# A change to a kernel

A Trainium2 kernel in raw Bass. Each change is traced through the code before it is run; then its result is given, and at the end why.

## The inputs

From the reference program:

~~~python
kernel_name = 'mk_gnn_ffn_d1_gnn_r16_6a6ccc'
~~~

The reference program's inputs, by name, type and shape:

~~~text
x: float32 [3125, 768]
src: int32 [50000]
dst: int32 [50000]
L0_gnn_W0: float32 [768, 768]
L0_gnn_al0: float32 [12, 64]
L0_gnn_ar0: float32 [12, 64]
L0_gnn_b0: float32 [768]
L0_gnn_W1: float32 [768, 768]
L0_gnn_al1: float32 [12, 64]
L0_gnn_ar1: float32 [12, 64]
L0_gnn_b1: float32 [768]
L0_gnn_W2: float32 [768, 768]
L0_gnn_al2: float32 [1, 768]
L0_gnn_ar2: float32 [1, 768]
L0_gnn_b2: float32 [768]
L0_ffn_Wr: float32 [8, 768]
L0_ffn_Wi: float32 [8, 192, 768]
L0_ffn_bi: float32 [8, 192]
L0_ffn_Wo: float32 [8, 768, 192]
L0_ffn_bo: float32 [8, 768]
~~~

## The kernel

This version passes the check below. Parts that the changes do not touch are left out, as marked.

~~~python
from contextlib import ExitStack
import concourse.bass as bass
from concourse import mybir
F32 = mybir.dt.float32
F32R = mybir.dt.float32r
BF16 = mybir.dt.bfloat16
I32 = mybir.dt.int32
U32 = mybir.dt.uint32
U8 = mybir.dt.uint8
ALU = mybir.AluOpType
ACT = mybir.ActivationFunctionType
AX_X = mybir.AxisListType.X
P = 128
N, D = 3125, 768
NE = 50000
NB = -(-N // P)
# ... lines 17 to 19 left out
ET = -(-NE // P)
HEADS = (12, 12, 1)
HMAX = max(HEADS)
G = 5
# ... lines 24 to 30 stand in the diff
NG = V // G
NI = -(-NG // NBUF)
LAST_GROUPS = NG - (NI - 1) * NBUF
ROW = D + HMAX
# ... lines 35 to 39 left out
EX, FF = 8, 192
# ... lines 41 to 52 left out
class Chain:
    def __init__(self, eng, sem):
        self.eng, self.sem, self.base, self.turns = eng, sem, 0, 0
    def link(self, instruction):
        self.mark(instruction)
        self.follow()
    def mark(self, instruction):
        instruction.then_inc(self.sem, 1)
        self.base += 1
    def follow(self):
        self.eng.wait_ge(self.sem, self.base + self.turns)
    def enter(self, turn, per):
        self.start, self.per, self.turns = self.base, per, turn * per
# ... lines 66 to 78 left out
def gnn_ffn(nc, x, edges, gnn, ffn, out):
    with ExitStack() as ctx:
        def sb(name, shape, dt=F32):
            return ctx.enter_context(nc.sbuf_tensor(name, shape, dt))
        def sem(name):
            return ctx.enter_context(nc.semaphore(name))
# ... lines 85 to 88 left out
        turned_kept = nc.dram_tensor("turned_kept", (P, NG, G * P), BF16, kind="Internal").ap()
        mixed = [nc.dram_tensor(f"mixed{l}", (NPAD, D), F32, kind="Internal").ap() for l in range(3)]
        PS = ctx.enter_context(nc.psum_tensor("PS", [P, 8, 512], F32))
        with nc.sbuf_tensor("arena_h", [P, 2 * IN_ARENA * G * SLOT], BF16) as arena_h:
            pass
        arena = sb("arena", [P, IN_ARENA * G * SLOT])
        with nc.sbuf_tensor("W_rest_r", [P, 3, KC, D + 2 * HMAX], F32R) as W_rest_r:
            pass
        W = sb("W", [P, 3, KC, D + 2 * HMAX])
        with nc.sbuf_tensor("parts", [P, RING, 2, ROW], F32R) as parts:
            with nc.sbuf_tensor("S_weighted", [P, NBUF, G, P], F32) as S_weighted:
                pass
        with nc.sbuf_tensor("iota_i", [P, V], I32) as iota_i:
            pass
        with nc.sbuf_tensor("xT_rest", [P, 2, D], F32R) as xT_rest:
            with nc.sbuf_tensor("local_rows", [P, 4 * P], BF16) as local_rows:
                below = EX * 2 * 2 * HALF - KC * (D + 2 * HMAX) - 2 * D - 2 * P
                with nc.sbuf_tensor("below_W", [P, below], F32) as below_W:
                    with nc.sbuf_tensor("W_lead", [P, KC, D + 2 * HMAX], F32R) as W_lead:
# ... lines 108 to 118 left out
        token_i = sb("token_i", [P, NB], I32)
        token_of = sb("token_of", [P, NS], I32)
        target_of = sb("target_of", [P, NS], I32)
        gate_of = sb("gate_of", [P, NS])
        place_of = sb("place_of", [P, TOP, NB], I32)
        expert_at = sb("expert_at", [1, NS // 2, 4], I32)
# ... lines 125 to 127 left out
        zeros_h = sb("zeros_h", [P, 512], BF16)
        iota_row = sb("iota_row", [P, P])
        eps = sb("eps", [P, 2])
        src_k = sb("src_k", [P, V], I32)
# ... lines 132 to 138 stand in the diff
        ert = sb("ert", [P, NB, HMAX])
        erp = sb("erp", [P, NB * 3 * 2 * HMAX], BF16)
        gm = sb("gm", [P, HMAX])
        gmb = sb("gmb", [P, 2, HMAX])
        with nc.sbuf_tensor("place_first", [P, TOP, EARLY, P], BF16) as place_first:
            pass
        S = sb("S", [P, NBUF, G, P], F32R)
        with nc.sbuf_tensor("local_b", [P, NBUF, G * P], U8) as local_b:
            with nc.sbuf_tensor("ST_b", [P, NBUF, G * P], BF16) as ST_b:
                pass
        ST = sb("ST", [P, NBUF, G, P])
        with nc.sbuf_tensor("place_last", [P, TOP, NB - EARLY, P], BF16) as place_last:
            pass
        apart = sb("apart", [P, G, P])
        wt = sb("wt", [P, NBUF, G, HMAX])
        wu = sb("wu", [P, G, 2 * HMAX])
# ... lines 155 to 158 left out
        sums = sb("sums", [P, D])
# ... lines 160 to 169 left out
        s_rows_k = sem("s_rows_k"); s_rows_f = sem("s_rows_f"); s_turned = sem("s_turned"); s_tables = sem("s_tables")
# ... lines 171 to 183 left out
        s_leading = sem("s_leading"); s_rest = sem("s_rest"); s_ones = sem("s_ones")
        s_tick = sem("s_tick")
        s_z = [sem(f"s_z{j}") for j in range(U)]
        s_dl = sem("s_dl"); s_local = sem("s_local"); s_lb = [sem(f"s_lb{j}") for j in range(NBUF // 2)]
# ... lines 188 to 194 stand in the diff
        s_lg = sem("s_lg"); s_kept = [sem(f"s_kept{j}") for j in range(LN_OUT)]
        s_kept_x2 = [sem(f"s_kept_x2{j}") for j in range(LN_IN)]
        s_d = sem("s_d"); s_e = sem("s_e"); s_pairs = sem("s_pairs"); s_ranks = sem("s_ranks")
# ... lines 198 to 203 left out
        s_dve = sem("s_dve"); s_acts = sem("s_acts"); s_pool = sem("s_pool"); s_den = sem("s_den"); s_tick_act = sem("s_tick_act"); s_tick_dve = sem("s_tick_dve")
        flat_PS = PS[:, :, :].rearrange("p b n -> p (b n)")
        AHEAD = U
        def sweep_nodes(eng, stages, chain=None, per=0, count=NB, rolled=True, start=0):
            def steps(i, ts):
# ... lines 209 to 212 left out
            if not rolled:
                steps(None, range(-max(lead for _, lead in stages), count - min(lead for _, lead in stages)))
                return
            steps(None, range(start - max(lead for _, lead in stages), 2))
            trips = (count - 4) // 2
            with eng.Fori(1, 1 + trips) as i:
                if chain:
                    chain.enter(i - 1, per)
                steps(i, (0, 1))
            if chain:
                chain.leave(trips)
            steps(None, range(2 + 2 * trips, count - min(lead for _, lead in stages)))
        def free_again(eng, b, sem, l):
            if b.reuse:
                eng.wait_ge(sem, b.n + (NB * l - 1))
        def W_low(l, k):
            return W_rest_r[:, l, k, 0:z_width(l)]
        def turned_banks(l, q):
            return flat_banks(2 * ((q + l) % 2))
        def z_width(l):
            return D + 2 * HEADS[l]
        def flat_banks(b):
            return PS[:, b:b + 2, :].rearrange("p b n -> p (b n)")
        def sum_width(l):
            return D + max(HEADS[l], 2)
# ... lines 238 to 250 left out
        def edge_heads(l, jj, n=1):
            return group_rows(l, jj)[:, :, D:D + n * HEADS[l]]
        def group_bank(jj):
# ... lines 254 to 259 stand in the diff
            return group_bank(jj)[:, 2 * P:2 * P + G * HEADS[l]].rearrange("p (g h) -> p g h", g=G)
        def split_before(l):
            left_out = [sum(at >= LAST_GROUPS * G for at in x) for x in SPLIT[:l]]
            return NI * sum(len(x) for x in SPLIT[:l]) - sum(left_out)
        def uses(jj):
            return NI if jj < LAST_GROUPS else NI - 1
# ... lines 266 to 269 left out
        def bk_f():
            return prep(V, V)
        def entered():
            return prep(2 * V, V)[0:NB - 1]
        def rows_f():
            return prep(3 * V, 4 * 2 * P)
        def tile_ends():
            return gate[:, 48:56].bitcast(I32)
# ... lines 278 to 283 left out
        def held_sums(b):
            return flat_W[:, bass.ds((b % HELD) * D + W_REST, D)]
# ... lines 286 to 296 left out
        def ln_banks(b):
            return flat_banks(2 * ((b + 1) % 2))
# ... lines 299 to 352 left out
        def _(sp):
# ... lines 354 to 374 left out
            def copy_x(b):
                sp.dma_start(out[bass.ds(b.row0(), b.rows), :], x[bass.ds(b.row0(), b.rows), :]).then_inc(s_base, 16)
            for l in range(3):
                if l:
                    sp.wait_ge(s_agg, V * l + AHEAD - 2 * G)
# ... lines 380 to 395 left out
                def keep_turned(g):
                    groups, jj = min(2, NG - g), g % NBUF
                    sp.wait_ge(s_ST, g + groups)
                    sp.dma_start(turned_kept[:, g:g + groups, :], ST_b[:, jj:jj + groups, :]).then_inc(s_kept_ST[jj // 2], 16)
                if l == 1:
                    for j in range(NBUF // 2):
                        sp.wait_ge(s_kept_ST[j], 16 * len(range(2 * j, NG, NBUF)))
                for g in range(0, NG, 2):
                    groups = min(2, NG - g)
                    used = max(0, g + groups - NBUF)
                    jj = g % NBUF
                    if l:
                        sp.wait_ge(s_er, NG * l + used)
                        sp.dma_start(ST_b[:, jj:jj + groups, :], turned_kept[:, g:g + groups, :]).then_inc(s_lb[jj // 2], 16)
# ... lines 410 to 412 left out
                    sp.dma_start(local_b[:, jj:jj + groups, :].rearrange("p g e -> p (g e)"),
                                 local[g * G:(g + groups) * G, :].rearrange("g e -> (g e)").partition_broadcast(P)
                                 ).then_inc(s_lb[jj // 2], 16)
# ... lines 416 to 433 left out
            sp.wait_ge(s_agg, V * 3 + AHEAD - 2 * G)
            for b in range(early):
                load_sums(b)
            sp.wait_ge(s_agg, V * 3 + AHEAD - G)
# ... lines 438 to 454 left out
        def _(pool):
# ... lines 456 to 475 left out
            pool.sem_inc(s_tick)
            for c in range(4):
                n = min(P, V - c * P)
                nc.gpsimd.indirect_dma_start(ek[0:n, c * 2 * P:(c + 1) * 2 * P], None, edges[:, :],
                                             bass.IndirectOffsetOnAxis(tki[0:n, c:c + 1], 0)).then_inc(s_rows_k, 16)
            def store(l):
                def run(b):
# ... lines 483 to 485 left out
                    pool.sem_inc(s_tick)
                    nc.gpsimd.dma_start(table[l][bass.ds(b.row0(), P), 0:table_width(l)],
                                        zr(b.q, table_width(l))).then_inc(s_stored[b.q], 16)
                    if l == 1:
                        nc.gpsimd.dma_start(out[bass.ds(b.row0(), P), :], last_bias[:, :], accum_op=ALU.add).then_inc(s_bias_added, 16)
                    if l == 2:
                        nc.gpsimd.dma_start(out[bass.ds(b.row0(), P), :], zr(b.q, D), accum_op=ALU.add).then_inc(s_x_kept[b.q], 16)
                return run
            def keep_rows(b):
                pool.wait_ge(s_turnable, b + 1)
                pool.sem_inc(s_tick)
# ... lines 497 to 502 left out
            def add_to_tokens(n):
# ... lines 504 to 512 left out
                pool.sem_inc(s_tick)
                nc.gpsimd.indirect_dma_start(out[:, :], bass.IndirectOffsetOnAxis(
                    target_of[:, n:n + 1].bitcast(U32), 0), zr(n % 2, D), None, compute_op=ALU.add).then_inc(s_added[n % 2], 16)
            for l in range(3):
# ... lines 517 to 528 left out
                pool.sem_inc(s_tick)
                for k in range(V):
                    pool.wait_ge(s_agg, V * l + k + 1)
# ... lines 532 to 534 left out
                    nc.gpsimd.indirect_dma_start(
                        edge_row(l, k % U)[:, 0:table_width(l)], None, table[l][:, :],
                        bass.IndirectOffsetOnAxis(src_k[:, k:k + 1].bitcast(U32), 0)).then_inc(s_z[k % U], 16)
# ... lines 538 to 550 left out
        def _(act):
# ... lines 552 to 564 left out
            def make_xT(l, banks):
                def xt(b):
                    act.wait_ge(s_xTp, b.n + (NB * l + 1))
                    free_again(act, b, s_zp, l)
                    nc.scalar.activation(xT_lead(b.q), banks(b.q)[:, 0:D], ACT.Copy).then_inc(s_xT, 1)
# ... lines 570 to 583 left out
            def lead_of_W(l, ks):
                if l:
                    act.wait_ge(s_waug, KC + l)
                for k in ks:
                    if l == 0:
                        act.wait_ge(s_waug, k + 1)
                    nc.scalar.activation(W_lead[:, k, 0:z_width(l)], W[:, l, k, 0:z_width(l)], ACT.Copy).then_inc(s_W_lead, 1)
            def node_sweep(l):
                xt = make_xT(l, lambda q: turned_banks(l, q))
                finish_rows = make_finish(l)
                def copy_z(b):
# ... lines 595 to 600 left out
                    nc.scalar.activation(zr(b.q, z_width(l)), flat_banks(4 + 2 * b.q)[:, 0:z_width(l)],
                                         ACT.Copy).then_inc(s_zr, 1)
# ... lines 603 to 609 left out
            def edge_sweep(l):
                H = HEADS[l]
                def leading(g, i, jj):
                    for j in range(G):
# ... lines 614 to 618 left out
                        if H > 1:
                            act.wait_ge(s_msg, g * G + (V * l + j + 1))
                        else:
                            act.wait_ge(s_exp, g + (NG * l + 1))
                        act.wait_ge(s_agg, U * i + (V * l + at + 1))
                        if H > 1:
                            nc.scalar.activation(parts[:, n, 0, 0:D + H], row[:, 0:D + H], ACT.Copy).then_inc(s_leading, 1)
                        else:
                            weight = row[:, D:D + 1]
                            nc.scalar.activation(parts[:, n, 0, D:D + 2], weight.broadcast_to([P, 2]), ACT.Copy)
                            nc.scalar.activation(parts[:, n, 0, 0:D], row[:, 0:D], ACT.Copy,
                                                 scale=weight).then_inc(s_leading, 1)
                def close_blocks(g):
                    lo, hi = nc.values_load_multi_w_load_instructions(
                        b_g[0:1, bass.ds(g, 1), 0:2].rearrange("o g j -> o (g j)"),
                        engines=[mybir.EngineType.Activation], min_val=0, max_val=NB,
                        skip_runtime_bounds_check_because="b(k) is a sum of NB - 1 comparisons")[1]
                    with act.If(lo < hi):
                        with act.Fori(lo, hi) as b:
                            close(b)
                def close(b):
                    end = act.value_load(ends[0:1, bass.ds(b, 1)], min_val=0, max_val=V)
                    odd = (b + l) % 2
                    at = flat_PS[:, bass.ds(odd * 1024, 1024)].rearrange("p (c n) -> p c n", c=2)
                    total = HALF + max(H, 2)
                    act.wait_ge(s_agg, end + (V * l + AHEAD))
                    act.sem_inc(s_tick_act)
                    nc.scalar.activation(den[:, :, :].rearrange("p b h -> p (b h)")[:, bass.ds(b * H, H)],
                                         at[:, 1, total - H:total], ACT.Copy).then_inc(s_den, 1)
                    act.wait_ge(s_sums_st, b * 16 + 16 * (NB * l + 1))
                    act.sem_inc(s_tick_act)
                    home = held_sums(b) if l == 2 else sums[:, :]
                    nc.scalar.activation(home.rearrange("p (c n) -> p c n", c=2), at[:, :, 0:HALF], ACT.Copy).then_inc(s_sums, 1)
                    act.wait_ge(s_sums, b + (NB * l + 1))
# ... lines 653 to 659 stand in the diff
                    if H > 1:
                        nc.scalar.activation(weights_of(l, jj), wt[:, jj, :, 0:H], ACT.Exp)
                    nc.scalar.activation(edge_heads(l, jj), wt[:, jj, :, 0:H], ACT.Exp).then_inc(s_exp, 1)
                def one_hots(g, jj):
                    act.wait_ge(s_agg, G * g + (V * l + AHEAD - (NBUF - 1) * G))
                    if l or not isinstance(g, int) or g:
                        act.wait_ge(s_S, g + NG * l)
                    for j in range(G):
                        o = nc.scalar.activation(apart[:, j, :], iota_row[:, :], ACT.Abs, scale=-1.0,
                                                 bias=dst_k[:, bass.ds(g * G + j, 1)])
                    o.then_inc(s_apart, 1)
                    act.wait_ge(s_apart, g + (NG * sum(h > 1 for h in HEADS[:l]) + 1))
                    nc.scalar.activation(S[:, jj, :, :], apart[:, :, :], ACT.Relu, scale=-1.0,
                                         bias=ones[:, 0:1]).then_inc(s_S, 1)
                def body(i, last, first=False):
                    groups = LAST_GROUPS if last else NBUF
                    for jj in range(groups):
                        g = NBUF * i + jj
                        leading(g, i, jj)
                        if not (last and jj == groups - 1):
                            weights(g + 1, (jj + 1) % NBUF)
                        if jj or not first:
                            close_blocks(g - 1)
                        if H > 1 and (not last or jj + 2 < groups):
                            one_hots(g + 2, (jj + 2) % NBUF)
# ... lines 685 to 689 left out
                body(0, False, first=True)
                with act.Fori(1, NI - 1) as i:
                    body(i, False)
                body(NI - 1, True)
                if l < 2:
                    make_finish(l + 1)(Block(0))
                close_blocks(NG - 1)
                if l < 2:
                    act.wait_ge(s_agg, V * (l + 1) + AHEAD)
# ... lines 699 to 715 left out
            def turned_rows(b):
# ... lines 717 to 719 left out
                nc.scalar.activation(ln_xT(b), ln_banks(b)[:, 0:D], ACT.Copy).then_inc(s_xT, 1)
            def logits_rows(b):
# ... lines 722 to 724 left out
                nc.scalar.activation(logits_turned(b), ln_banks(b)[0:EX, 7 * P:8 * P], ACT.Copy).then_inc(s_lgT_rows, 1)
# ... lines 726 to 737 left out
            for j in range(TOP):
                act.wait_ge(s_slotted, j + 1)
                nc.scalar.activation(numbers()[:, 1, j], at_slot()[:, j], ACT.Copy,
# ... lines 741 to 744 left out
            def copy_xT(b):
                act.wait_ge(s_xgTp, b.n + 1)
                if b.reuse:
                    act.wait_ge(s_up, b.n - 1)
                nc.scalar.activation(token_xT(b.q), flat_banks(0)[:, 0:D], ACT.Copy).then_inc(s_xgT, 1)
            sweep_nodes(act, [(gelu, 0), (copy_xT, 1)], count=NS)
# ... lines 751 to 757 stand in the diff
            pe.wait_ge(s_prep, 1)
            nc.tensor.matmul(PS[:, 0, 0:NB - 1], ones[:, :], tiles_below(), start=True, stop=True)
            nc.tensor.matmul(PS[0:NB - 1, 1, 4:5], tiles_below(), ones[:, 0:1], start=True, stop=True).then_inc(s_cnt, 1)
            pe.wait_ge(s_prep, 2)
            nc.tensor.matmul(PS[:, 4, 0:V], ones[0:NB - 1, :], entered(), start=True, stop=True)
            for c in range(4):
                n = min(P, V - c * P)
                last = nc.tensor.matmul(PS[0:n, 1, c:c + 1], entered()[:, c * P:c * P + n], ones[0:NB - 1, 0:1],
                                        start=True, stop=True)
            last.then_inc(s_tk, 1)
            pe.wait_ge(s_rows_f, 1)
            for j in range(2):
                for c in range(4):
                    n = min(P, V - c * P)
                    last = nc.tensor.transpose(PS[:, 2 + j, c * P:c * P + n],
                                               rows_f()[0:n, (2 * c + j) * P:(2 * c + j + 1) * P], ident[0:n, 0:n])
            last.then_inc(s_turned, 1)
            def turn_rows(l, banks):
                def turn(b):
# ... lines 777 to 783 stand in the diff
                    o.then_inc(s_xTp, 1)
                return turn
            def node_sweep(l):
# ... lines 787 to 809 left out
                H = HEADS[l]
# ... lines 811 to 813 left out
                pe.wait_ge(s_diag, l + 1)
                nc.tensor.matmul(PS[:, 7, P:P + H], ones[0:H, :], gmb[0:H, 0, 0:H], start=True, stop=True).then_inc(s_gmB, 1)
            def edge_sweep(l):
# ... lines 817 to 841 stand in the diff
                        pe.wait_ge(s_rest, len(SPLIT[l]) * i + (n + 1 + split_before(l)))
                        onehot = S[:, jj, j, :]
                        rows = [parts[:, n, part, :] for part in range(2)]
                    else:
# ... lines 846 to 882 stand in the diff
            def turn(b):
                pe.wait_ge(s_turnable, b + 1)
                if b >= 2:
# ... lines 886 to 890 left out
            def logits(b):
# ... lines 892 to 899 left out
            def ranks(b0, b1, part):
                pe.wait_ge(s_pairs, part)
# ... lines 902 to 905 left out
            for b in range(NB + 4):
                if 2 <= b <= NB + 1:
                    logits(b - 2)
# ... lines 909 to 915 stand in the diff
                    turn(b)
                if b == NB - 3:
                    ranks(0, EARLY, 1)
# ... lines 919 to 939 left out
            def turn_tokens(b):
# ... lines 941 to 943 left out
                for k in range(KC):
                    o = nc.tensor.transpose(flat_banks(0)[:, k * P:(k + 1) * P], token_rows(b.n)[:, k * P:(k + 1) * P],
                                            ident[:, :])
                o.then_inc(s_xgTp, 1)
            def up(b):
                if b.q == 0:
                    experts[:] = nc.values_load_multi_w_load_instructions(
                        expert_at[0:1, bass.ds(b.turn, 1), 0:3].rearrange("o s j -> o (s j)"),
                        engines=[mybir.EngineType.PE], min_val=0, max_val=EX - 1,
# ... lines 953 to 958 left out
                for k in range(KC):
                    o = nc.tensor.matmul(to, token_xT(b.q)[:, k * P:(k + 1) * P], WiT[:, k, bass.ds(e * FF, FF)],
                                         start=(k == 0), stop=(k == KC - 1))
                o.then_inc(s_up, 1)
            def down(b):
# ... lines 964 to 966 left out
                flat = WoT[:, :, :, :, :].rearrange("p e c j d -> p (e c j d)")
# ... lines 968 to 988 left out
        def _(dve):
            dc = Chain(dve, s_dve)
            link = dc.link
            dve.wait_ge(s_const, 12)
            def augment(l, k, j):
                H = HEADS[l]
                link(nc.vector.tensor_tensor(product, W[:, l, k, 0:D], vectors(l, j), ALU.mult))
                link(nc.vector.tensor_reduce(W[:, l, k, D + j * H:D + (j + 1) * H],
                                             product.rearrange("p (h d) -> p h d", h=H), AX_X, ALU.add))
            product = x2(0)
            def augment_first(ks):
                for k in ks:
                    for j in range(2):
                        augment(0, k, j)
                    dve.sem_inc(s_waug, 1)
            tail = V - 3 * P
            enter, enter_at, visit = gate[:, 8:8 + NB - 1], gate[0:NB - 1, 80:81], gate[:, 84:88]
# ... lines 1006 to 1008 left out
            link(nc.vector.tensor_scalar(enter, iota_f()[:, 0:NB - 1], float(P), float(P), ALU.mult, ALU.add))
            link(nc.vector.tensor_scalar(visit, iota_row[:, 0:4], float(P), own[:, 0:1], ALU.mult, ALU.add))
            link(nc.vector.tensor_scalar(late, visit[0:tail, 3:4], float(VISITS), 1000.0 * P, ALU.is_ge, ALU.mult))
# ... lines 1012 to 1014 left out
            below = rows_f()[:, 0:(NB - 1) * 4].rearrange("p (b c) -> p b c", c=4)
            link(nc.vector.tensor_tensor(below, ends_f.unsqueeze(1).broadcast_to([P, NB - 1, 4]),
                                         enter.unsqueeze(2).broadcast_to([P, NB - 1, 4]), ALU.is_lt))
            nc.vector.tensor_reduce(tiles_below(), below, AX_X, ALU.add).then_inc(s_prep, 1)
# ... lines 1019 to 1022 left out
            link(nc.vector.scalar_tensor_tensor(out=enter, in0=iota_f()[:, 0:NB - 1], scalar=1.0, in1=PS[:, 0, 0:NB - 1],
# ... lines 1024 to 1029 left out
            link(nc.vector.tensor_tensor(tile[:, 0:3], visit[:, 0:3], PS[:, 1, 0:3], ALU.subtract))
            link(nc.vector.tensor_tensor(tile[0:tail, 3:4], visit[0:tail, 3:4], PS[0:tail, 1, 3:4], ALU.subtract))
            nc.vector.tensor_scalar(gate[:, 0:3].bitcast(U32), tile[:, 0:3], float(ET - 1), None, ALU.min).then_inc(s_tki, 1)
            nc.vector.tensor_scalar(gate[0:tail, 3:4].bitcast(U32), tile[0:tail, 3:4], float(ET - 1), None, ALU.min).then_inc(s_tki, 1)
            link(nc.vector.tensor_scalar(base[:, 0:3], PS[:, 1, 0:3], float(P), None, ALU.mult))
            link(nc.vector.scalar_tensor_tensor(out=base[0:tail, 3:4], in0=PS[0:tail, 1, 3:4], scalar=float(P), in1=late,
                                                op0=ALU.mult, op1=ALU.add))
            link(nc.vector.tensor_copy(bk_f(), PS[:, 4, 0:V]))
            link(nc.vector.tensor_copy(b_k[0:1, 0:V], bk_f()[0:1, :]))
            link(nc.vector.memset(b_k[0:1, V:V + 1], NB))
            starts = b_k[0:1, 0:V].rearrange("o (g j) -> o g j", j=G)
# ... lines 1041 to 1048 stand in the diff
            dve.wait_ge(s_rows_k, 16 * 4)
            three = 3 * 2 * P
            link(nc.vector.tensor_copy(rows_f()[:, 0:three], rows_f()[:, 0:three].bitcast(I32)))
            link(nc.vector.tensor_copy(rows_f()[0:tail, three:], rows_f()[0:tail, three:].bitcast(I32)))
            dve.sem_inc(s_rows_f, 1)
            augment_first((5,))
            for c in range(4):
                n = min(P, V - c * P)
                link(nc.vector.tensor_scalar(local_rows[0:n, c * P:(c + 1) * P], rows_f()[0:n, (2 * c + 1) * P:(2 * c + 2) * P],
                                             base[0:n, c:c + 1], -1.0, ALU.subtract, ALU.max))
# ... lines 1059 to 1061 left out
            def tables():
                dve.wait_ge(s_turned, 1)
                link(nc.vector.tensor_copy(src_k[:, :], PS[:, 2, 0:V]))
                link(nc.vector.scalar_tensor_tensor(out=dst_k[:, :], in0=bk_f(), scalar=-float(P), in1=PS[:, 3, 0:V],
                                                    op0=ALU.mult, op1=ALU.add))
                if V > VISITS:
                    link(nc.vector.memset(dst_k[:, VISITS:V], NO_NODE))
                dve.sem_inc(s_tables, 1)
            W_parts = [(l, k, j) for l in (1, 2) for k in range(KC) for j in range(2)]
            def augment_next(b):
# ... lines 1072 to 1075 left out
                if W_parts:
                    l, k, j = W_parts.pop(0)
                    augment(l, k, j)
                    if (k, j) == (KC - 1, 1):
                        dve.sem_inc(s_waug, 1)
            def in_ready(b, l):
                per = (1, 2, 2)[l]
                uses = NB // 2 + 1 - b.q
                dve.wait_ge(s_in[b.q], 16 * per * b.turn + 16 * (per + uses * sum((1, 2, 2)[:l])))
            def moments(b, rows):
# ... lines 1086 to 1088 left out
                dve.sem_inc(s_tick_dve)
# ... lines 1090 to 1097 left out
            def denominators(l, first=0, last=NB):
                some = den_flat(l)[:, first * HEADS[l]:last * HEADS[l]]
                dve.wait_ge(s_den, NB * l + last)
                link(nc.vector.tensor_scalar(some, some, 1.0e-37, None, ALU.max))
                link(nc.vector.reciprocal(some, some))
            def divided(b, u, l):
                H = HEADS[l]
# ... lines 1105 to 1107 left out
            def rest_of_W(l, ks, done):
                for n, k in enumerate(ks):
                    dve.wait_ge(s_W_lead, KC * l + done + n + 1)
                    nc.vector.tensor_tensor(W_low(l, k), W[:, l, k, 0:z_width(l)], f32(W_lead[:, k, 0:z_width(l)]),
                                            ALU.subtract).then_inc(s_W_rest, 1)
            def node_sweep(l):
                H = HEADS[l]
# ... lines 1115 to 1124 left out
                def finish(b):
# ... lines 1126 to 1133 left out
                    dve.sem_inc(s_rows, 1)
                    dve.sem_inc(s_in_used, 1)
                def end(b):
                    dve.wait_ge(s_zr, b.n + (NB * l + 1))
                    el, er = zr(b.q, D + H)[:, D:D + H], zr(b.q, D + 2 * H)[:, D + H:D + 2 * H]
# ... lines 1139 to 1142 left out
                    dve.sem_inc(s_tab, 1)
                def rest_of_rows(b):
                    dve.wait_ge(s_xT, b.n + (NB * l + 1))
                    nc.vector.tensor_tensor(xT_rest[:, b.q, :], turned_banks(l, b.q)[:, 0:D], f32(xT_lead(b.q)),
                                            ALU.subtract).then_inc(s_xT_rest, 1)
# ... lines 1148 to 1150 left out
                else:
# ... lines 1152 to 1156 left out
                    dve.wait_ge(s_agg, V * l + AHEAD - G)
# ... lines 1158 to 1168 left out
                else:
                    stages = [(finish, 1), (end, -1), (begin, 2), (rest_of_rows, 1)]
                    sweep_nodes(dve, stages, dc, 2 * (4 + (2 if H > 1 else 1)), start=2)
                dve.wait_ge(s_gmT, l + 1)
                link(nc.vector.tensor_reduce(gmb[0:H, 1, 0:1], PS[0:H, 7, 0:P], AX_X, ALU.max))
                nc.vector.tensor_scalar(gmb[0:H, 0, 0:H], ident[0:H, 0:H], gmb[0:H, 1, 0:1], None,
                                        ALU.mult).then_inc(s_diag, 1)
# ... lines 1176 to 1180 left out
                if H > 1:
                    link(nc.vector.tensor_reduce(shift[:, :], PS[:, 7, P:P + H], AX_X, ALU.max))
                    link(nc.vector.tensor_scalar(shift[:, :], shift[:, :], 0.0, None, ALU.max))
                    link(nc.vector.tensor_tensor(first, ert3, highest, ALU.add))
                    link(nc.vector.scalar_tensor_tensor(out=first, in0=first, scalar=SLOPE, in1=first, op0=ALU.mult, op1=ALU.max))
                    link(nc.vector.tensor_scalar(first, first, -1.0, shift[:, 0:1], ALU.mult, ALU.add))
                    link(nc.vector.scalar_tensor_tensor(out=second, in0=ert3, scalar=SLOPE, in1=first, op0=ALU.mult, op1=ALU.add))
                    link(nc.vector.tensor_tensor(first, ert3, first, ALU.add))
                else:
                    link(nc.vector.tensor_copy(first, ert3))
                    link(nc.vector.tensor_tensor(ert3, ert3, highest, ALU.add))
                    link(nc.vector.scalar_tensor_tensor(out=second, in0=ert3, scalar=SLOPE, in1=ert3, op0=ALU.mult, op1=ALU.max))
                part = [erp[:, 0:NB * 6 * H].rearrange("p (b j h) -> p b j h", b=NB, j=3)[:, :, j, :] for j in range(3)]
                link(nc.vector.tensor_copy(part[0], e3))
                link(nc.vector.tensor_tensor(e3, e3, part[0], ALU.subtract))
                link(nc.vector.tensor_copy(part[1], e3))
                nc.vector.tensor_tensor(part[2], e3, part[1], ALU.subtract).then_inc(s_erm, 1)
            def edge_sweep(l):
                H = HEADS[l]
                def turned(g, i, jj):
                    dve.wait_ge(s_lb[jj // 2], 16 * i + 16)
                    if not isinstance(i, int) or i:
                        dve.wait_ge(s_kept_ST[jj // 2], 16 * i)
                    nc.vector.tensor_scalar(ST_b[:, jj, :], local_b[:, jj, :], own_code[:, 0:1], None,
                                            ALU.is_equal).then_inc(s_ST, 1)
# ... lines 1206 to 1222 stand in the diff
                    def both_logits():
                        dve.wait_ge(s_er, g + (NG * l + 1))
                        for j in range(jj * G, (jj + 1) * G):
                            dve.wait_ge(s_z[j], 16 * i + 16 * (uses(jj) * l + 1))
                        dc.mark(nc.vector.scalar_tensor_tensor(out=wu[:, :, 0:2 * H], in0=edge_heads(l, jj, 2), scalar=shift[:, 0:1],
                                                               in1=er, op0=ALU.subtract, op1=ALU.add))
                    def higher():
                        dc.follow()
# ... lines 1231 to 1237 stand in the diff
                    if H > 1:
                        z = row[:, 0:D].rearrange("p (h d) -> p h d", h=H)
                        a = weights_of(l, jj)[:, j, :].unsqueeze(2).broadcast_to([P, H, D // H])
                        nc.vector.tensor_tensor(z, z, a, ALU.mult).then_inc(s_msg, 1)
                    elif at in SPLIT[l]:
                        nc.vector.tensor_scalar(S[:, jj, j, :], columns(jj), dst_k[:, bass.ds(g * G + j, 1)], None,
                                                ALU.is_equal).then_inc(s_msg, 1)
                        rest(g, i, jj, j)
                    else:
                        nc.vector.tensor_scalar(S_weighted[:, jj, j, :], columns(jj), dst_k[:, bass.ds(g * G + j, 1)],
                                                row[:, D:D + 1], ALU.is_equal, ALU.mult).then_inc(s_msg, 1)
                def rest(g, i, jj, j):
# ... lines 1250 to 1253 left out
                    high, low = (parts[:, n, part, :] for part in range(2))
                    if H > 1:
                        nc.vector.tensor_tensor(low[:, 0:D + H], row[:, 0:D + H], f32(high[:, 0:D + H]), ALU.subtract).then_inc(s_rest, 1)
                    else:
                        weight = row[:, D:D + 1]
                        nc.vector.tensor_tensor(low[:, D:D + 2], weight.broadcast_to([P, 2]), f32(high[:, D:D + 2]), ALU.subtract)
                        nc.vector.scalar_tensor_tensor(out=low[:, 0:D], in0=row[:, 0:D], scalar=weight,
                                                       in1=f32(high[:, 0:D]), op0=ALU.mult, op1=ALU.subtract).then_inc(s_rest, 1)
                def weigh(g, i, jj, steps, turn_next):
                    dve.wait_ge(s_exp, g + (NG * l + 1))
                    if H == 1:
                        dve.wait_ge(s_agg, G * g + (V * l + G))
                    for j in range(G):
                        message(g, i, jj, j)
                        if H > 1 and j >= 2 and jj * G + j - 2 in SPLIT[l]:
# ... lines 1269 to 1278 stand in the diff
                        more = jj + 1 < left
                        steps = exponents(g + 1, i + (jj + 1) // NBUF, (jj + 1) % NBUF) if more else None
                        weigh(g, i, jj, steps, left > NBUF + jj)
                if H == 1:
                    for jj in range(NBUF):
                        o = nc.vector.tensor_copy(columns(jj), iota_row[:, :])
                    dc.link(o)
                    dve.sem_inc(s_columns)
                for jj in range(NBUF if l == 0 else 0):
# ... lines 1288 to 1290 left out
                if H == 1:
# ... lines 1292 to 1295 left out
                    dc.link(o)
                for step in exponents(0, 0, 0):
                    step()
                if H == 1:
                    for q in range(2):
                        dve.wait_ge(s_x_kept[q], 16 * (NB // 2 + 1 - q))
                    for jj in range(2, NBUF):
                        o = nc.vector.memset(group_rows(l, jj)[:, :, D + 1:D + 2], 1.0)
# ... lines 1304 to 1310 stand in the diff
                body(NI - 1, LAST_GROUPS)
            for l in range(3):
                node_sweep(l)
                edge_sweep(l)
            def bound(b):
# ... lines 1316 to 1318 left out
                nc.vector.scalar_tensor_tensor(out=st[:, 14:15], in0=st[:, 12:13], scalar=-1.0, in1=st[:, 15:16],
                                               op0=ALU.mult, op1=ALU.mult).then_inc(s_bound, 1)
            def summed(b):
# ... lines 1322 to 1325 left out
                nc.vector.scalar_tensor_tensor(out=u, in0=u, scalar=den_flat(2)[:, b:b + 1], in1=ln_kept(b),
                                               op0=ALU.mult, op1=ALU.add).then_inc(s_summed, 1)
# ... lines 1328 to 1340 left out
            def constants():
                link(ts(rising, iota_row[:, 0:EX], -1.0, float(EX), ALU.mult, ALU.add))
                link(ts(real, own[:, 0:1], float(LAST), None, ALU.is_lt))
# ... lines 1344 to 1346 left out
                link(ts(spare, iota_row[:, 0:NS], 0.0, own[:, 0:1], ALU.mult, ALU.add))
                link(ts(spare, spare, float(NPAD), None, ALU.add))
                odd_spare = spare.rearrange("p (i s) -> p i s", s=2)[:, :, 1]
                link(ts(odd_spare, odd_spare, float(P), None, ALU.add))
                link(ts(routing("spare_number"), spare, 1.0, None, ALU.add))
            def choose(b0, b1, choices):
# ... lines 1353 to 1376 left out
                if b1 == NB:
                    last = one[:, :, n - 1, :]
# ... lines 1379 to 1381 left out
            def places_of_pairs(b0, b1, part):
# ... lines 1383 to 1385 left out
                dve.wait_ge(s_ranks, part)
# ... lines 1387 to 1398 left out
            def places_in_slots(b0, b1):
# ... lines 1400 to 1411 left out
                if b1 == NB:
                    last = place[:, :, b1 - b0 - 1:b1 - b0]
# ... lines 1414 to 1435 left out
            dve.sem_inc(s_d, 1)
# ... lines 1437 to 1458 left out
            for j in range(TOP):
# ... lines 1460 to 1462 left out
                tt(numbers()[:, 0, j], at_slot()[:, j], iota_row[:, 0:NB].unsqueeze(2).broadcast_to(shape),
                   ALU.mult).then_inc(s_onehots, 1)
                one_hot_places(EARLY, NB, place_last, j)
                dve.sem_inc(s_late_places, 1)
# ... lines 1467 to 1498 left out
            for j in range(TOP):
                shape = [P, 3, NB, NS]
                tt(at_gate()[:, :, j], at_slot()[:, j].unsqueeze(1).broadcast_to(shape),
                   gates_bank[:, :, j].unsqueeze(3).broadcast_to(shape), ALU.mult).then_inc(s_gated, 1)
# ... lines 1503 to 1509 left out
            def copy_y(b):
# ... lines 1511 to 1515 left out
                nc.vector.tensor_scalar(zr(b.q, D).rearrange("p (c d) -> p c d", c=2),
                                        PS[:, 4 + 2 * b.q:6 + 2 * b.q, 0:HALF], gate_of[:, bass.ds(b.n, 1)], None,
                                        ALU.mult).then_inc(s_y, 1)
# ... lines 1519 to 1524 left out
            def add_bias(b):
                if b.q == 0:
                    owners[:] = nc.values_load_multi_w_load_instructions(
                        expert_at[0:1, bass.ds(b.turn, 1), 1:3].rearrange("o s j -> o (s j)"),
                        engines=[mybir.EngineType.DVE], min_val=0, max_val=EX - 1,
# ... lines 1530 to 1570 left out
~~~

## The check

Each version is built for the chip and then run in the instruction-level simulator with its race detector on. The run must end, and the outputs must be finite and agree with the reference within bounds. A version can fail by a data race, a semaphore race, a deadlock, NaN or inf, wrong values, a read of memory that it has not written, or a refusal by the build. The simulator fills memory that was never written with NaN and refuses most reads of bytes that still belong to an earlier tile.

## Change 1, to the kernel above

~~~diff
--- before.py
+++ after.py
@@ -24,7 +24,9 @@
 NBUF = 4
 IN_ARENA = 3
 ER_LEAD = 3
-LOW = 256
+WAIT_BITS = 255
+EVEN_BANK, ODD_BANK = 1024, 2048
+LATER = 4096
 U = G * NBUF
 VISITS = ET + NB - 1
 V = -(-VISITS // G) * G
@@ -132,7 +134,7 @@
         dst_k = sb("dst_k", [P, V])
         b_k = sb("b_k", [1, V + 1], I32)
         b_g = sb("b_g", [1, NG, 4], U8)
-        b_of = sb("b_of", [1, NG + ER_LEAD, 8], I32)
+        b_of = sb("b_of", [1, NG, 8], I32)
         ends = sb("ends", [1, NB], I32)
         turns = sb("turns", [1, NS], U8)
         erm = sb("erm", [P, NB, 2 * HMAX])
@@ -188,7 +190,7 @@
         s_kept_ST = [sem(f"s_kept_ST{j}") for j in range(NBUF // 2)]
         s_columns = sem("s_columns")
         s_S = sem("s_S"); s_apart = sem("s_apart"); s_ST = sem("s_ST"); s_er = sem("s_er"); s_pre = sem("s_pre")
-        s_exp = sem("s_exp"); s_msg = sem("s_msg"); s_agg = sem("s_agg"); s_acc_free = sem("s_acc_free")
+        s_exp = sem("s_exp"); s_msg = sem("s_msg"); s_agg = sem("s_agg"); s_acc_free = [sem(f"s_acc_free{l}") for l in range(3)]
         s_sums = sem("s_sums"); s_sums_st = sem("s_sums_st")
         s_router = sem("s_router"); s_summed = sem("s_summed"); s_turnable = sem("s_turnable")
         s_ln_in = [sem(f"s_ln_in{j}") for j in range(LN_IN)]; s_bound = sem("s_bound")
@@ -254,6 +256,8 @@
             return PS[:, 4 + jj, :]
         def er_of(l, jj):
             return group_bank(jj)[:, 0:G * 2 * HEADS[l]].rearrange("p (g h) -> p g h", g=G)
+        def er_parts(jj):
+            return group_bank(jj)[:, 0:G * 6].rearrange("p (g h) -> p g h", g=G)
         def columns(jj):
             return group_bank(jj)[:, P:2 * P]
         def weights_of(l, jj):
@@ -653,7 +657,7 @@
                     act.wait_ge(s_den, b + (NB * l + 1))
                     act.sem_inc(s_tick_act)
                     nc.scalar.activation(at[:, :, 0:total], zeros[:, :].unsqueeze(2).broadcast_to([P, 2, total]),
-                                         ACT.Copy).then_inc(s_acc_free, 1)
+                                         ACT.Copy).then_inc(s_acc_free[l], 1)
                     act.dma_start(mixed[l][bass.ds(b * P, P), :], home).then_inc(s_sums_st, 16)
                 def weights(g, jj):
                     act.wait_ge(s_pre, g + (NG * l + 1))
@@ -751,7 +755,8 @@
         @block.tensor
         def _(pe):
             pe.sem_inc(s_agg, AHEAD)
-            pe.sem_inc(s_acc_free, 2)
+            for l in range(3):
+                pe.sem_inc(s_acc_free[l], 2)
             pe.sem_inc(s_sums_st, 16)
             pe.sem_inc(s_y, 2)
             pe.wait_ge(s_const, 12)
@@ -777,7 +782,7 @@
                     pe.wait_ge(s_rows, b.n + (NB * l + 1))
                     free_again(pe, b, s_xT_rest, l)
                     if l and b.fixed and b.n < 2:
-                        pe.wait_ge(s_acc_free, NB * l + 1 + b.n)
+                        pe.wait_ge(s_acc_free[l - 1], NB + 1 + b.n)
                     for k in range(KC):
                         o = nc.tensor.transpose(banks(b.q)[:, k * P:(k + 1) * P], xr(b.q)[:, k * P:(k + 1) * P],
                                                 ident[:, :])
@@ -817,25 +822,38 @@
                 H = HEADS[l]
                 for bank in range(4):
                     nc.tensor.matmul(PS[:, bank, :], zeros_h[:, 0:P], zeros_h[:, :], start=True, stop=True)
-                def blocks_of(g):
+                def words_of(g):
                     return nc.values_load_multi_w_load_instructions(
-                        b_of[0:1, bass.ds(g, 1), 0:G].rearrange("o i j -> o (i j)"), engines=[mybir.EngineType.PE],
-                        min_val=0, max_val=NB - 1,
+                        b_of[0:1, g:g + 1, 0:G].rearrange("o i j -> o (i j)"), engines=[mybir.EngineType.PE],
+                        min_val=0, max_val=LATER * NB,
                         skip_runtime_bounds_check_because="b(k) is a sum of NB - 1 comparisons")[1]
-                def er_of_edges(lap, g, jj, j, b):
+                def bank_of(word):
+                    bank = word & EVEN_BANK if l % 2 == 0 else (word & ODD_BANK) >> 1
+                    return bank.with_bounds(min_val=0, max_val=1024)
+                def later(word):
+                    return (word >> 12).with_bounds(min_val=0, max_val=NB - 1)
+                def er_of_edges(g, j, b):
+                    jj = g % NBUF
                     if j == 0 and l == 0:
                         pe.wait_ge(s_ST, g + 1)
                     if j == 0 and l:
-                        pe.wait_ge(s_lb[jj // 2], 16 * lap + 16 * (uses(jj - jj % 2) * l + 1))
-                    for part in range(3):
+                        pe.wait_ge(s_lb[jj // 2], 16 * (g // NBUF) + 16 * (uses(jj - jj % 2) * l + 1))
+                    if H == 1:
+                        o = nc.tensor.matmul(er_parts(jj)[:, j, :], ST_b[:, jj, j * P:(j + 1) * P],
+                                             erp[:, bass.ds(b * 6, 6)], start=True, stop=True)
+                    for part in range(3 if H > 1 else 0):
                         o = nc.tensor.matmul(er_of(l, jj)[:, j, :], ST_b[:, jj, j * P:(j + 1) * P],
                                              erp[:, bass.ds(b * (6 * H) + part * 2 * H, 2 * H)],
                                              start=(part == 0), stop=(part == 2))
                     if j == G - 1:
                         o.then_inc(s_er, 1)
-                def add_up(g, i, jj, j, b):
+                def add_up(g, j, word):
+                    i, jj = g // NBUF, g % NBUF
                     at = jj * G + j
-                    odd = (b + l) % 2
+                    bank = bank_of(word)
+                    if H > 1 and j == 0:
+                        pe.wait_ge(s_S, g + (NG * l + 1))
+                    pe.wait_ge(s_acc_free[l], word & WAIT_BITS)
                     flat = PS[:, :, :].rearrange("p b n -> p (b n)")
                     if at in SPLIT[l]:
                         n = SPLIT[l].index(at)
@@ -846,37 +864,27 @@
                         pe.wait_ge(s_msg, g * G + (V * l + j + 1))
                         onehot = f32(S[:, jj, j, :]) if H > 1 else S_weighted[:, jj, j, :]
                         rows = [edge_row(l, at)]
-                    pe.wait_ge(s_acc_free, (b & (LOW - 1)) + (NB * l + 1))
-                    if H > 1 and j == 0:
-                        pe.wait_ge(s_S, g + (NG * l + 1))
                     for c, n in ((0, HALF), (1, sum_width(l) - HALF)):
                         for row in rows:
-                            o = nc.tensor.matmul(flat[:, bass.ds(odd * 1024 + 512 * c, n)], onehot,
+                            o = nc.tensor.matmul(flat[:, bass.ds(bank + 512 * c, n)], onehot,
                                                  row[:, c * HALF:c * HALF + n], start=False, stop=True, skip_group_check=True)
                     o.then_inc(s_agg, 1)
-                def body(i, last):
-                    groups = LAST_GROUPS if last else NBUF
-                    for jj in range(groups):
-                        g = NBUF * i + jj
-                        ahead = not last or jj + ER_LEAD < groups
-                        now = blocks_of(g)
-                        for j in range(G):
-                            add_up(g, i, jj, j, now[j])
-                            if j == 0 and ahead:
-                                later = blocks_of(g + ER_LEAD)
-                            if j in (1, 3) and ahead:
-                                for n in ((0, 1), (2, 3, 4))[j // 2]:
-                                    er_of_edges(i + (jj + ER_LEAD) // NBUF, g + ER_LEAD, (jj + ER_LEAD) % NBUF, n, later[n])
+                def sums(g):
+                    words = words_of(g)
+                    for j in range(G):
+                        add_up(g, j, words[j])
+                        if j in (1, 3) and g + ER_LEAD < NG:
+                            for n in ((0, 1), (2, 3, 4))[j // 2]:
+                                er_of_edges(g + ER_LEAD, n, later(words[n]))
                 pe.wait_ge(s_erm, l + 1)
                 if H == 1:
                     pe.wait_ge(s_columns, 1)
                 for g in range(ER_LEAD):
-                    now = blocks_of(g)
+                    words = words_of(g)
                     for j in range(G):
-                        er_of_edges(0, g, g, j, now[j])
-                with pe.Fori(0, NI - 1) as i:
-                    body(i, False)
-                body(NI - 1, True)
+                        er_of_edges(g, j, ((words[j] & WAIT_BITS) - 1).with_bounds(min_val=0, max_val=NB - 1))
+                for g in range(NG):
+                    sums(g)
             for l in range(3):
                 node_sweep(l)
                 edge_sweep(l)
@@ -909,7 +917,7 @@
                 if b >= 4:
                     logits_back(b - 4)
                 if b < 2:
-                    pe.wait_ge(s_acc_free, NB * 3 + 1 + b)
+                    pe.wait_ge(s_acc_free[2], NB + 1 + b)
                 if b < NB:
                     if b >= 2:
                         pe.wait_ge(s_lgT_rows, b - 1)
@@ -1041,8 +1049,17 @@
             link(nc.vector.memset(b_g[0:1, :, :], NB))
             link(nc.vector.tensor_copy(b_g[0:1, :, 0:1], starts[:, :, 0:1]))
             link(nc.vector.tensor_copy(b_g[0:1, 0:NG - 1, 1:2], starts[:, 1:NG, 0:1]))
-            link(nc.vector.memset(b_of[0:1, :, :], 0))
-            link(nc.vector.tensor_copy(b_of[0:1, 0:NG, 0:G], starts))
+            blocks = bk_f()[0:1, :].rearrange("o (g j) -> o g j", j=G)
+            words, odd = b_of[0:1, :, 0:G], rows_f()[0:1, 0:V].rearrange("o (g j) -> o g j", j=G)
+            odd_i = rows_f()[0:1, V:2 * V].bitcast(I32).rearrange("o (g j) -> o g j", j=G)
+            link(nc.vector.tensor_scalar(odd_i, starts, 1, None, ALU.bitwise_and))
+            link(nc.vector.tensor_copy(odd, odd_i))
+            link(nc.vector.scalar_tensor_tensor(out=odd, in0=odd, scalar=float(EVEN_BANK - ODD_BANK), in1=blocks,
+                                                op0=ALU.mult, op1=ALU.add))
+            link(nc.vector.tensor_scalar(odd, odd, float(ODD_BANK + 1), None, ALU.add))
+            link(nc.vector.tensor_copy(words, odd))
+            link(nc.vector.scalar_tensor_tensor(out=words[:, 0:NG - ER_LEAD], in0=blocks[:, ER_LEAD:], scalar=float(LATER),
+                                                in1=odd[:, 0:NG - ER_LEAD], op0=ALU.mult, op1=ALU.add))
             link(nc.vector.tensor_copy(ends[0:1, 0:NB - 1], enter[0:1, :]))
             link(nc.vector.memset(ends[0:1, NB - 1:NB], V))
             augment_first((2, 3, 4))
@@ -1206,17 +1223,21 @@
                 def exponents(g, i, jj):
                     er = er_of(l, jj)
                     t, u = wt[:, jj, :, 0:H], wu[:, :, 0:H]
+                    both = wu[:, :, 2:4]
+                    def destination():
+                        dve.wait_ge(s_er, g + (NG * l + 1))
+                        dc.mark(nc.vector.tensor_reduce(both, er_parts(jj).rearrange("p g (t h) -> p g h t", t=3), AX_X, ALU.add))
                     def logits():
-                        dve.wait_ge(s_er, g + (NG * l + 1))
+                        dc.follow()
                         for j in range(jj * G, (jj + 1) * G):
                             dve.wait_ge(s_z[j], 16 * i + 16 * (uses(jj) * l + 1))
-                        dc.mark(nc.vector.tensor_tensor(u, edge_heads(l, jj), er[:, :, 0:H], ALU.add))
+                        dc.mark(nc.vector.tensor_tensor(u, edge_heads(l, jj), both[:, :, 0:1], ALU.add))
                     def leaky():
                         dc.follow()
                         dc.mark(nc.vector.scalar_tensor_tensor(out=u, in0=u, scalar=SLOPE, in1=u, op0=ALU.mult, op1=ALU.max))
                     def less_bound():
                         dc.follow()
-                        dc.mark(nc.vector.tensor_tensor(u, u, er[:, :, H:2 * H], ALU.subtract))
+                        dc.mark(nc.vector.tensor_tensor(u, u, both[:, :, 1:2], ALU.subtract))
                     def limit():
                         dc.follow()
                         nc.vector.tensor_scalar(t, u, 0.0, None, ALU.min).then_inc(s_pre, 1)
@@ -1231,7 +1252,7 @@
                         nc.vector.tensor_tensor(t, u, wu[:, :, H:2 * H], ALU.max).then_inc(s_pre, 1)
                     if H > 1:
                         return both_logits, higher
-                    return logits, leaky, less_bound, limit
+                    return destination, logits, leaky, less_bound, limit
                 def message(g, i, jj, j):
                     at = jj * G + j
                     row = edge_row(l, at)
@@ -1269,10 +1290,12 @@
                             rest(g, i, jj, j - 2)
                         if j == 1 and turn_next and l == 0:
                             turned(g + NBUF, i + 1, jj)
-                        if steps and 1 <= j <= min(3, len(steps)):
+                        if steps and H > 1 and 1 <= j <= 2:
                             steps[j - 1]()
-                        if j == 3 and steps and H == 1:
-                            steps[3]()
+                        if steps and H == 1 and j <= 3:
+                            steps[j]()
+                        if steps and H == 1 and j == 3:
+                            steps[4]()
                 def body(i, left=NG):
                     for jj in range(min(NBUF, left)):
                         g = NBUF * i + jj
@@ -1304,7 +1327,7 @@
                     dc.link(o)
                 body(0)
                 with dve.Fori(1, NI - 2) as i:
-                    dc.enter(i - 1, (1 if H > 1 else 3) * NBUF)
+                    dc.enter(i - 1, (1 if H > 1 else 4) * NBUF)
                     body(i)
                 dc.leave(NI - 3)
                 body(NI - 2, NBUF + LAST_GROUPS)
~~~

### Trace

1. Diff in order.
- Constants: `LOW` goes; `WAIT_BITS` 255, `EVEN_BANK` 1024, `ODD_BANK` 2048, `LATER` 4096 arrive.
- `b_of` shrinks from `NG + ER_LEAD` rows to `NG`.
- `s_acc_free` becomes three semaphores.
- `er_parts(jj)`: columns 0:30 of bank 4+jj.
- ACT `close` increments `s_acc_free[l]`.
- PE gives each of the three an initial 2; the `turn_rows` wait becomes `s_acc_free[l - 1] >= NB + 1 + b.n`.
- PE `edge_sweep`: packed words, bank by mask, full unroll over g, one 6-wide er matmul for H == 1, `s_S` wait moved earlier.
- PE ending waits on `s_acc_free[2]`.
- DVE setup: words computed with scratch in `rows_f()`.
- DVE `exponents`: a new `destination` step, reading PSUM into `wu[:, :, 2:4]`.
- DVE `weigh`: step schedule; `dc.enter` goes from 3 to 4 per group.

2. Sizes. N=3125 gives NB=25; NE=50000 gives ET=391; VISITS=415; V=415; NG=83; NI=21; LAST_GROUPS=3; ER_LEAD=3.

3. Word encoding. An even b gives 2049+b, which is 2048 plus b+1. An odd b gives b-1024+2049 = 1024 plus b+1. For even l, `word & EVEN_BANK` is 1024 exactly for odd b; for odd l, `(word & ODD_BANK) >> 1` is 1024 exactly for even b. Both match the removed `odd = (b + l) % 2`. `word & WAIT_BITS` is b+1, at most 25. The largest word is 4096*24+2048+25 = 100377, below `LATER * NB` = 102400, and exact in fp32. `word >> 12` gives the block of group g+3, since the low part stays below 4096. Rows 80 to 82 keep no later part, and `g + ER_LEAD < NG` stops at g=79.

4. `b_of` coverage. `tensor_copy(words, odd)` writes [0:83, 0:5], exactly what `words_of` loads. Columns 5 to 7 are now unwritten but `0:G` excludes them. PE loads come after `pe.wait_ge(s_erm, l + 1)`, which DVE raises after its linked setup.

5. Does the split `s_acc_free` drop an order between layers? Block b of layer l waits for b+1 with 2 initial, so b-1 closes, blocks 0 to b-2; the same as before inside a layer. Across layers, the node sweep for l waits 26 and then 27 on `s_acc_free[l - 1]`, so all 25 closes are in before layer l's zeroing matmuls in queue order. The ending waits 26 and 27 on `s_acc_free[2]`. PE's own initial increments precede its waits in its stream. Order is kept.

6. PE order. For g=0: `s_S >= 1`, then `s_acc_free[l] >= b+1`, then messages. ACT's `one_hots(g+2)` runs two groups ahead, so moving the `s_S` wait earlier adds no cycle. er of group 3 is issued at j=1 and j=3 of group 0, as before; at g=79 er of group 82 is issued, the last one. The PSUM offset is 0 or 1024 plus 512c, inside banks 0 to 3.

7. er parts for H == 1. `erp` is laid out `(b j h)` with j=3, h=2, so `b * 6` with width 6 covers the three parts. `er_parts` gives five groups of 6; the rearrange `(t h) -> h t` sums over t into [P, 5, 2]. Its single input is PSUM and its output SBUF, legal for VectorE. Columns 0:30 do not meet `columns(jj)` at 128:256.

8. Does `destination` overwrite `both` too early? Group g's `less_bound` is the last reader; `limit` begins with `dc.follow()`, so that read is complete before the next group's `destination`. Marks per group are destination, logits, leaky, less_bound: four, equal to the new `enter` value. `steps[0..3]` at j=0..3 and `steps[4]` at j=3 run all five. `destination(g+1)` needs er issued in `sums(g-2)`, whose messages DVE has already produced; no cycle.

9. DVE scratch. New lines write `odd = rows_f()[0:1, 0:415]` and `odd_i = rows_f()[0:1, 415:830]`; `rows_f()` is `prep(3 * V, 4 * 2 * P)`, 1024 columns, so both fit. Question: who else holds these bytes now? Before them, `below` used `rows_f()[:, 0:96]` and ended at `s_prep`. After them stands `dve.wait_ge(s_rows_k, 16 * 4)`, followed by `tensor_copy(rows_f()[:, 0:three], rows_f()[:, 0:three].bitcast(I32))`. That is an in-place conversion of integers already lying in `rows_f()`.

10. The integers come from the four GpSimd gathers `indirect_dma_start(ek[0:n, c * 2 * P:(c + 1) * 2 * P], ... tki ...).then_inc(s_rows_k, 16)`. `ek` has the same 4*2*P columns, and `s_rows_k` is raised by these gathers in the printed code. The definition of `ek` is left out; the conversion after the `s_rows_k` wait shows that it must be the integer view of `rows_f()`.

11. When may the gathers start? Their indices are `tki`, from the tile numbers that DVE writes into `gate[:, 0:4]` with `then_inc(s_tki, 1)` twice. Those writes precede `base`, `bk_f`, `b_k`, `starts` and all the new lines. Pool's waiting lines are left out, but the printed DVE code between the `s_tki` increments and the scratch offers Pool no later signal that marks the scratch as finished; the removed `b_of` lines touched no `rows_f()` byte in this window.

12. By hand: DVE raises `s_tki` to 2. Pool issues c=0, writing partition 0, columns 0:256; c=1 writes 256:512; c=2 512:768; c=3 768:1024. Meanwhile DVE writes partition 0 columns 415:830 with `bitwise_and`, then columns 0:415 four times in all (copy, two arithmetic steps, and reads into `words`). Columns 0:830 of partition 0 are written by both sides. DVE's `link` orders only DVE with itself, and its wait on `s_rows_k` stands after the scratch, so no line orders the gather writes with these accesses.

13. Could order arise by DVE being quick? The Trainium skill's DMA page leaves a kernel author only the completion semaphore for ordering a DMA's writes; speed is not order. Whichever lands last corrupts either the words (wrong banks and waits) or the edge rows of partition 0, so src/dst tables would also be wrong.

14. Ranking. The encoding, the semaphores and the er steps close. The unclosed place is the use of `rows_f()` as scratch while the gathers into the same bytes are in flight. It lies in the setup, before any edge sweep, and is unordered on every schedule, so the race detector is expected to report it before wrong values can surface. The forecast is a data race.

Verdict before the run: it fails with a data race (chance of passing: 6 in 100).

### Result

The version failed with a data race.

~~~text
RaceCondition: Single-core race (core 0)
WRITE(ST) without proper synchronization with prior op WRITE(ST) that updates s_rows_k to 32, but this WRITE only waited on s_rows_k >= 0. The prior op is SDMA packets on SWDGE queue 0 (qPoolDynamic) engines 0,1,2,3,4,5,6,7,8,9,10,11,12,13,14,15 (#1 on engine 0).
Prior Instruction I-699 :  PL DMACopy out=[dt.int32@ST_set+1501:[[2560, 128], [1, 256]]] in=[dt.int32@in_edges_set:[[256, 391], [1, 256]], dt.uint32@gate_set+1:[[96, 128], [1, 1]], R[Pool_last_index_697]] queue=qPoolDynamic mode=Copy oob_is_err=True cce_op=AluOpType.bypass single_packet=False ant_dge_precooked=False  update:S[s_rows_k]+=16
Current Instruction I-67857 : DVE TensorScalarPtr wait:S[s_dve]>=27 out=[dt.int32@ST_set+1660:[[2560, 1], [1, 415]]] in=[dt.int32@b_k_set:[[416, 1], [1, 415]], 1] op0=AluOpType.bitwise_and reverse0=False op1=AluOpType.bypass reverse1=False apply_transpose=False is_tensor_scalar_addr=False is_scalar_tensor_tensor=False is_tensor_tensor_scan=False negate_second_output=False  update:S[s_dve]++1
~~~

## Trying a fix

Steps 9 to 12 found it: the write at `ST_set+1660` is `odd_i`, racing with gather c=1 at `ST_set+1501`, which brings `s_rows_k` to 32. `odd` at 1245 has the same slip. The repair needs gather-free scratch: `b_of` takes the integers, and `entered()`, already consumed by PE, takes `odd`.

~~~diff
--- before.py
+++ after.py
@@ -1051,8 +1051,7 @@
             link(nc.vector.tensor_copy(b_g[0:1, 0:NG - 1, 1:2], starts[:, 1:NG, 0:1]))
             blocks = bk_f()[0:1, :].rearrange("o (g j) -> o g j", j=G)
-            words, odd = b_of[0:1, :, 0:G], rows_f()[0:1, 0:V].rearrange("o (g j) -> o g j", j=G)
-            odd_i = rows_f()[0:1, V:2 * V].bitcast(I32).rearrange("o (g j) -> o g j", j=G)
-            link(nc.vector.tensor_scalar(odd_i, starts, 1, None, ALU.bitwise_and))
-            link(nc.vector.tensor_copy(odd, odd_i))
+            words, odd = b_of[0:1, :, 0:G], entered()[0:1, :].rearrange("o (g j) -> o g j", j=G)
+            link(nc.vector.tensor_scalar(words, starts, 1, None, ALU.bitwise_and))
+            link(nc.vector.tensor_copy(odd, words))
             link(nc.vector.scalar_tensor_tensor(out=odd, in0=odd, scalar=float(EVEN_BANK - ODD_BANK), in1=blocks,
                                                 op0=ALU.mult, op1=ALU.add))
~~~

No packing line touches gathered bytes any more. `entered()` is `prep(2 * V, V)`, ending where `rows_f()` begins; its last printed readers are the matmuls that raise `s_tk`, and DVE has already read their bank 1 result, so a wait on `s_tk` likely stands in the omitted lines. The risks are an omitted later reader of `entered()` and a second fault in the unrolled edge sweep or the new DVE steps. The encoding is unchanged, so a pass is likelier. Chance of passing: 80 in 100.

The patched version passed the check.

The run confirms that packing the words outside the gathered bytes removes the race, and no second fault showed; the patched version was not run on a chip. The patch cures the fault: it adds no wait and gives up only the separate `odd_i` view. That `entered()` is free rests on left-out lines, as the forecast said: a wait on `s_tk` must stand among them, and none of them may still need the old contents. The run reported nothing against it.

## Why change 1 failed

A later access to the bytes of a DMA's writes must be ordered after the DMA's completion, here through `s_rows_k`, and a compute access that is to come first must be ordered before the DMA is issued. The scratch lines had neither order with the gathers; this rests on the code and the message, and the Trainium skill's DMA page agrees. Before the change nothing in this window touched `rows_f()`: its use by `below` stands before the `s_tki` increments, and its next use after the wait on `s_rows_k`.

A chip can be harmed: scratch that lands on gathered edges destroys them, and a gather landing between scratch steps can destroy the words. A gather landing wholly after the scratch does no damage; the code forces none of these orders (not run).

The trace in hindsight. The forecast was right. Steps 9 to 12 decided it, naming the scratch, the gathers and the late wait, and the patched version, with the scratch moved off those bytes, passed.

Step 12 is false in "columns 0:415 four times in all": `odd` is written three times, by the copy, the `scalar_tensor_tensor` and the `tensor_scalar`; the later uses are reads.

Step 13 is false in "Whichever lands last corrupts": gathers landing after all the scratch leave both the edge rows and the words correct.

Step 10 inferred that `ek` is `rows_f()`, its definition being left out; the address 1501 = 3·415 + 256 confirms it. Step 11 rested on the left-out Pool wait; the reported missing order settles it for this pair.

To carry over. When setup code takes scratch from a buffer that an asynchronous gather fills, find the increment that releases the gather and the wait on its completion: scratch placed between them is unordered with it.
